# A change to a kernel

A Trainium2 kernel in raw Bass. Each change is traced through the code before it is run; then its result is given, and at the end why.

## The inputs

From the reference program:

~~~python
kernel_name = 'mk_conv_seq_d4_conv_nchw192_85d34d'
~~~

The reference program's inputs, by name, type and shape:

~~~text
x: float32 [4, 192, 56, 56]
L0_conv_bn_gamma: float32 [192]
L0_conv_bn_beta: float32 [192]
L0_conv_qkv_w: float32 [576, 192]
L0_conv_qkv_b: float32 [576]
L0_conv_dm_w: float32 [49, 64, 7, 7]
L0_conv_dm_b: float32 [49]
L0_conv_rel_bias: float32 [49, 6]
L0_conv_proj_w: float32 [192, 192]
L0_conv_proj_b: float32 [192]
L0_conv_c1_w: float32 [768, 192]
L0_conv_c1_b: float32 [768]
L0_conv_c2_w: float32 [192, 768]
L0_conv_c2_b: float32 [192]
L1_conv_wg1: float32 [32, 192]
L1_conv_bn2_g: float32 [32]
L1_conv_bn2_b: float32 [32]
L1_conv_bn2_m: float32 [32]
L1_conv_bn2_v: float32 [32]
L1_conv_wg2: float32 [32, 32]
L1_conv_bg2: float32 [32]
L1_conv_beta: float32 [1]
L1_conv_w1d: float32 [192, 192, 3]
L1_conv_b1d: float32 [192]
L1_conv_bn1_g: float32 [192]
L1_conv_bn1_b: float32 [192]
L1_conv_bn1_m: float32 [192]
L1_conv_bn1_v: float32 [192]
L2_conv_n1g: float32 [192]
L2_conv_n1b: float32 [192]
L2_conv_qkv_w: float32 [576, 192]
L2_conv_qkv_b: float32 [576]
L2_conv_temp: float32 [6, 1, 1]
L2_conv_rpb: float32 [225, 6]
L2_conv_proj_w: float32 [192, 192]
L2_conv_proj_b: float32 [192]
L2_conv_hft_w: float32 [192, 1, 3, 3]
L2_conv_hft_b: float32 [192]
L2_conv_n2g: float32 [192]
L2_conv_n2b: float32 [192]
L2_conv_fc1_w: float32 [768, 192]
L2_conv_fc1_b: float32 [768]
L2_conv_sgn_g: float32 [384]
L2_conv_sgn_b: float32 [384]
L2_conv_sg_w: float32 [384, 1, 3, 3]
L2_conv_sg_b: float32 [384]
L2_conv_fc2_w: float32 [192, 384]
L2_conv_fc2_b: float32 [192]
L3_conv_ln_w: float32 [192]
L3_conv_ln_b: float32 [192]
L3_conv_in_proj_w: float32 [384, 192]
L3_conv_conv_w: float32 [192, 1, 3, 3]
L3_conv_conv_b: float32 [192]
L3_conv_x_proj_w: float32 [4, 20, 192]
L3_conv_dt_proj_w: float32 [4, 192, 12]
L3_conv_dt_proj_b: float32 [4, 192]
L3_conv_A_log: float32 [4, 192, 4]
L3_conv_Ds: float32 [4, 192]
L3_conv_out_norm_w: float32 [192]
L3_conv_out_norm_b: float32 [192]
L3_conv_out_proj_w: float32 [192, 192]
~~~

## The kernel

This version passes the check below. Parts that the changes do not touch are left out, as marked.

~~~python
from contextlib import ExitStack, contextmanager
import concourse.bass as bass
from concourse import mybir
F32 = mybir.dt.float32
BF16 = mybir.dt.bfloat16
ALU = mybir.AluOpType
ACT = mybir.ActivationFunctionType
AX = mybir.AxisListType
B, C, H, W = 4, 192, 56, 56
N = H * W
G = 96
NCH = 7
CH = 8 * W
PW = 62
# ... lines 15 to 17 left out
PLACE = [0, 1, 2, 0, 1, 2, 3]
# ... lines 19 to 33 left out
def before(b, c, n, per=1):
    if isinstance(b, int) and NCH * b + c - n + 1 < 0:
        return 0
    return per * (NCH * b + c - n + 1)
NU = 6
# ... lines 39 to 54 stand in the diff
LOW_Y = [0, 1, 0, 1, 2, 0, 1, 2, 2, 3, 0, 0, 4, 3, 1, 5, 4, 3, 2, 1, 0, 6, 5, 4, 3, 2, 1, 0, 6, 5, 4, 3]
NF = 32
# ... lines 57 to 60 left out
NR = 10
# ... lines 62 to 70 left out
KD, NST, RANK = 4, 4, 12
# ... lines 72 to 92 left out
def before(b, c, n, per=1):
# ... lines 94 to 99 left out
    def sem(name):
        held.append(nc.alloc_semaphore(name))
        return held[-1]
# ... lines 103 to 105 left out
def batchnorm_qkv(nc, x, gamma, beta, qkv_wT, qkv_b, qkvp):
    with ExitStack() as ctx:
        sb = lambda name, shape, dt=F32: ctx.enter_context(nc.sbuf_tensor(name, shape, dt))
        sem = ctx.enter_context(stage_semaphores(nc))
# ... lines 110 to 119 left out
        bias = sb("a_bias", [G, 6])
# ... lines 121 to 133 left out
        product = sem("a_product")
# ... lines 135 to 225 left out
        def _(pe):
# ... lines 227 to 233 left out
            with pe.Fori(0, B) as b:
                for c in range(NCH):
                    for m in range(6):
# ... lines 237 to 245 left out
                        last.then_inc(product, 1)
def window_attention(nc, qkvp, dm_wT, dm_b, rel_bias, sel, onehot, ident, att):
    with ExitStack() as ctx:
# ... lines 249 to 255 stand in the diff
        selt = sb("b_sel", [128, CL, 124], BF16)
        hot = sb("b_hot", [112, NI], BF16)
# ... lines 258 to 270 stand in the diff
        pr = sb("b_pr", [112, NT, 126])
# ... lines 272 to 278 stand in the diff
        pO = pt("b_po")
        ptr = pt("b_ptr")
        pbt = pt("b_pbt", BF16, (128, 1024))
        const_loaded = sem("b_const_loaded")
        cleared = sem("b_cleared")
        weight_step = sem("b_weight_step")
        weight_ready = sem("b_weight_ready")
        bias_ready = sem("b_bias_ready")
# ... lines 287 to 299 stand in the diff
        exp_done = sem("b_exp_done")
        sum_step = sem("b_sum_step")
        prob_ready = sem("b_prob_ready")
        hi_ready = sem("b_hi_ready")
        rest_ready = sem("b_rest_ready")
        mid_ready = sem("b_mid_ready")
# ... lines 306 to 308 left out
        v_turned = sem("b_v_turned")
        v_evac = sem("b_v_evac")
# ... lines 311 to 315 left out
        stored = [sem(f"b_stored{i}") for i in range(2)]
        block = ctx.enter_context(nc.Block())
# ... lines 318 to 325 stand in the diff
            return keep(h), keep(h - 1), keep(h - 2), r
        def groups(x):
            hf, y = divmod(x, 8)
            dp, cp = divmod(y, 4)
            return hf, dp, 2 * cp
        @block.sync
# ... lines 332 to 339 stand in the diff
            def load_v(u):
                if u:
# ... lines 342 to 350 left out
            with nc.allow_non_contiguous_dma(reason="rows of one parity; weights, once"):
                load_head(0)
# ... lines 353 to 361 stand in the diff
                sp.dma_start(selt[:, :, :], sel).then_inc(const_loaded, 16)
                sp.dma_start(hot[:, :], onehot).then_inc(const_loaded, 16)
                sp.dma_start(idf[:, :], ident).then_inc(const_loaded, 16)
                load_v(0)
                for h in range(NH + 2):
                    if h + 1 < NH:
# ... lines 368 to 373 left out
            for i in range(2):
                sp.wait_ge(stored[i], 64 * NH)
        @block.tensor
# ... lines 377 to 418 stand in the diff
                if q == 0:
                    pe.wait_ge(v_loaded, 16 * (u + 1))
# ... lines 421 to 428 left out
            def turn_back(h, q):
                if q == 0:
                    pe.wait_ge(lo_ready, h + 1)
                    pe.wait_ge(mid_ready, h + 1)
# ... lines 433 to 439 left out
            def select(h, x):
                hf, dp, c0 = groups(x)
# ... lines 442 to 448 left out
                for c in range(c0, c0 + 2):
                    for sl in range(2):
                        half = slice(64 * sl, 64 * sl + 64)
# ... lines 452 to 454 left out
            def weigh(h, x):
# ... lines 456 to 464 left out
                for d in range(4):
                    for g in range(ng):
                        t, aa = divmod(4 * s + g, 2)
                        mm = pe.matmul(pO[32 * g:32 * g + 32, 112 * s:112 * s + 112],
                                       vt[:, 14 * hf + 4 * s + g + d, 32 * (h % 4):32 * (h % 4) + 32],
                                       band[hf][:, d, :, t, :, aa, :].rearrange("p c r i -> p r c i"), start=(d == 0), stop=(d == 3))
                mm.then_inc(weighted, 1)
# ... lines 472 to 478 stand in the diff
                    select(hs, SEL_AT.index(r))
                if hs is not None and r in PV_AT:
                    weigh(hs, PV_AT.index(r))
                if hb is not None and r in BACK_AT:
                    turn_back(hb, BACK_AT.index(r))
                if hb is not None and hb % 4 == 0 and r in VT_AT:
                    turn_v(hb // 4, VT_AT.index(r))
# ... lines 486 to 506 stand in the diff
                a.wait_ge(back_turned, 7 * h + q + 1)
                for dp in range(2):
                    last = a.activation(at[:, dp, :, 8 * q:8 * q + 8, :],
                                        pbt[:, 448 * dp:448 * dp + 448].rearrange("p (n c i) -> p c n i", c=CL, i=NI), ACT.Copy)
                last.then_inc(back_evac, 1)
            def values(u, q):
                nj = min(4, 31 - 4 * q)
                a.wait_ge(v_turned, 8 * u + q + 1)
                a.activation(vt[:, 4 * q:4 * q + nj, :], ptr[0:124, 0:128 * nj].rearrange("p (j c) -> p j c", c=128), ACT.Copy).then_inc(v_evac, 1)
            def band_of(h, x):
                hf, dp, c0 = groups(x)
# ... lines 518 to 524 left out
            def finish(h, hf):
                n = 2 * h + hf
                a.wait_ge(weighted, 4 * (n + 1))
                if n >= 2:
                    a.wait_ge(stored[n % 2], 64 * (n // 2))
# ... lines 530 to 621 stand in the diff
                src = ptr[0:112, :].rearrange("p (t r k) -> p t r k", t=4, r=2)[:, 0:nt, :, 0:TAPS]
                mt = mx[:, 8 * tg:8 * tg + 2 * nt]
                v.tensor_reduce(mt.rearrange("p (t r) -> p t r", r=2), src, AX.X, ALU.max).then_inc(max_found, 1)
                v.wait_ge(max_found, 4 * h + tg + 1)
                if tg == 0 and h:
                    v.wait_ge(hi_ready, h)
                v.tensor_tensor(pr[:, 4 * tg:4 * tg + nt, :].rearrange("p t (r k) -> p t r k", k=63)[:, :, :, 0:TAPS], src,
                                mt.rearrange("p (t r o) -> p t r o", r=2, o=1).broadcast_to([112, nt, 2, TAPS]),
                                ALU.subtract).then_inc(centred, 1)
            def normalise(h):
# ... lines 632 to 637 left out
                v.tensor_tensor(ptaps, ptaps, rr[:, :].rearrange("p (t r o) -> p t r o", r=2, o=1).broadcast_to([112, NT, 2, TAPS]),
                                ALU.mult).then_inc(prob_ready, 1)
            part_of = lambda i: px[:, :, :, 14 * i:14 * i + 14].rearrange("p (t r) d k -> p t (r d) k", r=2)
            wide = lambda t: t.rearrange("p t (q k) -> p t q k", k=14)
            def rest(h):
                v.wait_ge(hi_ready, h + 1)
                if h:
                    v.wait_ge(lo_ready, h)
                v.tensor_tensor(wide(res[:, :, :]), wide(pr[:, :, 0:112]), part_of(0), ALU.subtract).then_inc(rest_ready, 1)
            def low(h):
                v.wait_ge(mid_ready, h + 1)
                v.wait_ge(rest_ready, h + 1)
                v.tensor_tensor(part_of(2), wide(res[:, :, :]), part_of(1), ALU.subtract).then_inc(lo_ready, 1)
            def band_of(h, x):
                hf, dp, c0 = groups(x)
# ... lines 653 to 655 left out
                    v.wait_ge(weighted, 8 * h)
# ... lines 657 to 686 stand in the diff
    s = np.zeros((2, 64, CL, 2, PW), mybir.dt.np(BF16))
    for c in range(CL):
        for x in range(PW):
            for e in range(2):
                for part in range(3):
                    if (x - c) % CL < 7:
# ... lines 693 to 699 left out
    return np.tile(np.eye(NI, dtype=mybir.dt.np(BF16)), (2 * CL, 1))
def paired(ap):
    return ap.rearrange("(q t p) n -> q p t n", t=3, p=128)
def mixer(nc, x, att, proj_wT, proj_b, c1_wT, c1_b, c2_wT, c2_b, x1p, xp):
    with ExitStack() as ctx:
        sb = lambda name, shape, dt=F32: ctx.enter_context(nc.sbuf_tensor(name, shape, dt))
        pt = lambda name: ctx.enter_context(nc.psum_tensor(name, [128, 512], F32))
        sem = ctx.enter_context(stage_semaphores(nc))
# ... lines 708 to 725 left out
        cleared = sem("c_cleared")
# ... lines 727 to 745 left out
        slot = {key: 3 * i for i, key in enumerate(turn)}
# ... lines 747 to 860 left out
        def _(v):
# ... lines 862 to 875 left out
            def finish(s):
                q, c = divmod(s, NCH)
                o, k = s % 2, slot["mix", s]
                if s >= 2:
                    v.wait_ge(stored[o], 16 * (s // 2))
                if c == 0 and q:
                    v.wait_ge(pool_stored, 16 * q)
                for t in (0, 2, 1):
                    v.wait_ge(summed, k + place["mix"][t] + 1)
                    v.scalar_tensor_tensor(out[o][:, t, :, 3:3 + W], po[(k + place["mix"][t]) % 4][:, 0:CH].rearrange("p (h w) -> p h w", w=W),
                                           b2[:, t:t + 1], xa[o][:, t, :].rearrange("p (h w) -> p h w", w=W),
                                           ALU.add, ALU.add).then_inc(taken, 1)
                v.wait_ge(taken, k + 3)
                for t in range(3):
                    v.tensor_reduce(pool_sum[:, t, c, :], out[o][:, t, :, 3:3 + W].rearrange("p h (a w) -> p a h w", w=8),
                                    AX.XY, ALU.add).then_inc(pooled, 1)
# ... lines 892 to 896 left out
def channel_gate(nc, x1p, xp, wg1T, bn2, wg2T, bg2, beta, w1T, bn1, basis, chan, ident, gate):
    with ExitStack() as ctx:
        sb = lambda name, shape, dt=F32: ctx.enter_context(nc.sbuf_tensor(name, shape, dt))
        pt = lambda name: ctx.enter_context(nc.psum_tensor(name, [128, 512], F32))
        sem = ctx.enter_context(stage_semaphores(nc))
# ... lines 902 to 905 left out
        p2 = sb("g_p2", [NF, 4])
        vb = sb("g_vb", [NF, 2])
        p1 = sb("g_p1", [G, 2, 5])
        bas = sb("g_bas", [NF, 49])
        ch = sb("g_ch", [G, 2])
        idf = sb("g_idf", [128, 128])
# ... lines 912 to 918 left out
        ones = sb("g_ones", [NF, G])
# ... lines 920 to 940 left out
        product = sem("g_product")
# ... lines 942 to 1009 left out
        def _(a):
# ... lines 1011 to 1014 left out
            for c in range(NCH):
# ... lines 1016 to 1018 left out
                a.activation(act[c % 2][:, :, :], pg[c % 2][0:NF, 0:8 * PW].rearrange("p (h w) -> p h w", w=PW), ACT.Relu,
                             bias=s2[:, 1:2], scale=s2[:, 0:1]).then_inc(activated, 1)
# ... lines 1021 to 1095 left out
def window_inputs(nc, x1p, gate, n1g, n1b, qkv_wT, qkv_b, qkv_rows, temp, tempr, ident, qd, kd, vd):
    with ExitStack() as ctx:
        sb = lambda name, shape, dt=F32: ctx.enter_context(nc.sbuf_tensor(name, shape, dt))
        pt = lambda name, n=1: ctx.enter_context(nc.psum_tensor(name, [128, n, 512], F32))
        sem = ctx.enter_context(stage_semaphores(nc))
# ... lines 1101 to 1112 left out
        idf = sb("q_idf", [128, 128])
# ... lines 1114 to 1134 left out
        cleared = sem("q_cleared")
# ... lines 1136 to 1139 left out
        bias_ready = sem("q_bias_ready")
# ... lines 1141 to 1149 left out
        product = sem("q_product")
# ... lines 1151 to 1161 left out
        rows = lambda t: t.rearrange("(q t p) h w -> q p t (h w)", t=3, p=128)
# ... lines 1163 to 1215 left out
        def _(pe):
# ... lines 1217 to 1227 left out
            def inner(s, t, kk=slice(0, 128)):
                return xs[s % NX][kk, t, :, 3:3 + W]
# ... lines 1230 to 1388 left out
def window_strips(nc, qd, kd, vd, biasT, proj_wT, proj_b, ident, pout):
    with ExitStack() as ctx:
        sb = lambda name, shape, dt=F32: ctx.enter_context(nc.sbuf_tensor(name, shape, dt))
        pt = lambda name, n=1: ctx.enter_context(nc.psum_tensor(name, [128, n, 512], F32))
        sem = ctx.enter_context(stage_semaphores(nc))
# ... lines 1394 to 1400 left out
        idf = sb("d_idf", [128, 128])
        ones = sb("d_ones", [128, 32])
# ... lines 1403 to 1426 left out
        turned = sem("d_turned")
# ... lines 1428 to 1439 left out
        rows = lambda t: t.rearrange("(q t p) h w -> q p t (h w)", t=3, p=128)
# ... lines 1441 to 1604 left out
            def finish(s, t):
                if t == 0 and s >= 2:
                    a.wait_ge(stored[s % 2], 16 * (s // 2))
                a.wait_ge(projected, 3 * s + (2, 3, 2)[t])
                a.activation(out[s % 2][:, t, :], pP[:, (0, 0, 1)[t], 0:ON], ACT.Identity, bias=bp[:, t:t + 1]).then_inc(p_evac, 1)
# ... lines 1610 to 1680 left out
    for odd in range(2):
# ... lines 1682 to 1685 left out
def detail_filter(nc, x1p, gate, pout, hft_w, hft_b, ident, x1):
    with ExitStack() as ctx:
        sb = lambda name, shape, dt=F32: ctx.enter_context(nc.sbuf_tensor(name, shape, dt))
        pt = lambda name: ctx.enter_context(nc.psum_tensor(name, [128, 512], F32))
        sem = ctx.enter_context(stage_semaphores(nc))
        idf = sb("e_idf", [128, 128])
        hw = sb("e_hw", [128, 3, 9])
        hb = sb("e_hb", [128, 3])
# ... lines 1694 to 1707 left out
        pc = [[pt(f"e_pc{i}{t}") for t in range(2)] for i in range(2)]
# ... lines 1709 to 1711 left out
        cleared = sem("e_cleared")
# ... lines 1713 to 1720 left out
        conv_done = sem("e_conv_done")
# ... lines 1722 to 1727 left out
        rows = lambda t: t.rearrange("(q t p) h w -> q p t (h w)", t=3, p=128)
# ... lines 1729 to 1901 left out
def forward_block(nc, x1, n2g, n2b, fc1_wT, fc1_b, sgn_g, sgn_b, sg_w, sg_b, fc2_wT, fc2_b, ident, x3):
    with ExitStack() as ctx:
        sb = lambda name, shape, dt=F32: ctx.enter_context(nc.sbuf_tensor(name, shape, dt))
        pt = lambda name, n=1: ctx.enter_context(nc.psum_tensor(name, [128, n, 512], F32))
        sem = ctx.enter_context(stage_semaphores(nc))
# ... lines 1907 to 1918 left out
        idf = sb("j_idf", [128, 128])
# ... lines 1920 to 1938 left out
        p1 = [pt(f"j_p1{i}") for i in range(3)]
        p2 = [pt(f"j_p2{i}") for i in range(2)]
        par_loaded = sem("j_par_loaded")
        x_loaded = [sem(f"j_x_loaded{i}") for i in range(NX)]
        cleared = sem("j_cleared")
# ... lines 1944 to 1966 left out
        conv_done = sem("j_conv_done")
# ... lines 1968 to 1973 left out
        LAST = NS2 + 4
# ... lines 1975 to 1979 left out
        def inner(q, t, i):
            return zt[q % 3][:, t, 2 + i:18:2, 1:1 + W]
# ... lines 1982 to 2235 left out
            def finish(q, t):
                v.wait_ge(mixed, 3 * q + (1, 3, 2)[t])
                x = xs[q % NX][:, t, :]
                v.scalar_tensor_tensor(x, p2[0 if t < 2 else 1][:, 0, 0:CH], b2v[:, t:t + 1], x, ALU.add, ALU.add).then_inc(finished, 1)
# ... lines 2240 to 2279 left out
        sb = lambda name, shape, dt=F32: ctx.enter_context(nc.sbuf_tensor(name, shape, dt))
        pt = lambda name: ctx.enter_context(nc.psum_tensor(name, [G, 512], F32))
        sem = ctx.enter_context(stage_semaphores(nc))
# ... lines 2283 to 2288 left out
        cb = sb("f_cb", [G, 2])
        lg = sb("f_lg", [G, 2])
# ... lines 2291 to 2562 left out
        sb = lambda name, shape, dt=F32: ctx.enter_context(nc.sbuf_tensor(name, shape, dt))
        pt = lambda name: ctx.enter_context(nc.psum_tensor(name, [G, 512], F32))
        sem = ctx.enter_context(stage_semaphores(nc))
# ... lines 2566 to 2721 left out
        sb = lambda name, shape, dt=F32: ctx.enter_context(nc.sbuf_tensor(name, shape, dt))
        pt = lambda name, n=1: ctx.enter_context(nc.psum_tensor(name, [128, n, 512], F32))
        sem = ctx.enter_context(stage_semaphores(nc))
        wd = sb("s_wd", [RANK, KD, C])
        db = sb("s_db", [128, 3, KD])
        al = sb("s_al", [128, 3, KD * NST])
        dsk = sb("s_dsk", [128, 3, KD])
        dsum = sb("s_dsum", [128, 3])
        idf = sb("s_idf", [128, 128])
# ... lines 2731 to 2908 left out
            def column(q, i, c):
                a.wait_ge(bc_loaded, 32 * (q + 1))
                if q:
                    a.wait_ge(b_spread, UNITS * NSEC * q)
                    a.wait_ge(c_spread, UNITS * NSEC * q)
                a.activation(img(bcc[i][:, span(c)]), turned(bct[i][:, :])[:, 8 * c:8 * c + 8, :], ACT.Copy).then_inc(bcc_ready, 1)
# ... lines 2915 to 3094 left out
    two = lambda a: np.tile(a, (2, 1))
# ... lines 3096 to 3099 left out
        dm_wT=l0["dm_w"].transpose(1, 2, 3, 0), dm_b=l0["dm_b"], rel_bias=l0["rel_bias"], tap_sel=selector(), tap_block=column_block(),
# ... lines 3101 to 3136 left out
~~~

## The check

Each version is built for the chip and then run in the instruction-level simulator with its race detector on. The run must end, and the outputs must be finite and agree with the reference within bounds. A version can fail by a data race, a semaphore race, a deadlock, NaN or inf, wrong values, a read of memory that it has not written, or a refusal by the build. The simulator fills memory that was never written with NaN and refuses most reads of bytes that still belong to an earlier tile.

## Change 1, to the kernel above

~~~diff
--- before.py
+++ after.py
@@ -39,16 +39,15 @@
 TAPS = 49
 NT = 14
 NH = 4 * NU
-SLOTS = 80
-PHASES = (1, 2, 0, 3)
-TX = 30
+SLOTS = 52
+STARTS = (0, 8, 16, 24, 32, 36, 44, 52)
 CL = 8
 NI = 7
-SEL_AT = tuple(range(1, 17, 2)) + tuple(range(20, 36, 2))
-PV_AT = (19, 23, 27, 31, 39, 43, 47, 51)
-TURN_AT = (6, 10, 14, 18)
-BACK_AT = (46, 50, 54, 58, 62, 66, 70)
-VT_AT = (56, 59, 62, 65, 68, 71, 74, 77)
+SEL_AT = tuple(range(0, 32, 2))
+PV_AT = (19, 21, 23, 25, 33, 35, 37, 39)
+TURN_AT = (3, 6, 9, 12)
+BACK_AT = (32, 34, 36, 38, 40, 42, 44)
+VT_AT = (40, 41, 42, 44, 45, 46, 48, 49)
 F = 4 * C
 DCT = 7
 LOW_X = [0, 0, 1, 1, 0, 2, 2, 1, 2, 0, 3, 4, 0, 1, 3, 0, 1, 2, 3, 4, 5, 0, 1, 2, 3, 4, 5, 6, 1, 2, 3, 4]
@@ -249,7 +248,7 @@
         sb = lambda name, shape, dt=F32: ctx.enter_context(nc.sbuf_tensor(name, shape, dt))
         pt = lambda name, dt=F32, shape=(128, 512): ctx.enter_context(nc.psum_tensor(name, list(shape), dt))
         sem = ctx.enter_context(stage_semaphores(nc))
-        wdm = sb("b_wdm", [128, 9, 4, 128])
+        wdm = sb("b_wdm", [128, 13, 4, 113])
         rel = sb("b_rel", [128, 6])
         dmb = sb("b_dmb", [128, 1])
         mapb = sb("b_mapb", [128, 4, 6])
@@ -258,13 +257,20 @@
         idf = sb("b_idf", [128, 128])
         idb = sb("b_idb", [128, 128], BF16)
         qk = sb("b_qk", [128, 31, PW])
-        tb = [sb(f"b_tb{i}", [128, 6, 17, TX]) for i in range(2)]
+        dq = sb("b_dq", [128, 31, PW])
+        dp = sb("b_dp", [128, 31, PW])
+        ca = sb("b_ca", [128, 6, 31, 14])
+        cb = sb("b_cb", [128, 5, 31, 14])
+        ci = sb("b_ci", [128, 31, 15])
         vv = sb("b_v", [128, PW, PW])
         vt = sb("b_vt", [124, 31, 128])
-        mid1 = sb("b_mid1", [113, 14, 28])
-        plus = sb("b_plus", [113, 14, 28])
-        minus = sb("b_minus", [113, 14, 28])
-        lg = [sb(f"b_lg{i}", [128, 28, W]) for i in range(2)]
+        one = sb("b_one", [113, 392])
+        two = sb("b_two", [113, 392])
+        p1 = sb("b_p1", [113, 392])
+        m1 = sb("b_m1", [113, 392])
+        p2 = sb("b_p2", [113, 392])
+        m2 = sb("b_m2", [113, 392])
+        lg = sb("b_lg", [128, 28, W])
         mx = sb("b_mx", [112, 28])
         rs = sb("b_rs", [112, 28])
         rr = sb("b_rr", [112, 28])
@@ -272,7 +278,8 @@
         res = sb("b_res", [112, NT, 112])
         px = sb("b_px", [112, 28, 4, 64], BF16)
         at = sb("b_at", [128, 2, CL, 56, NI], BF16)
-        band = [sb(f"b_band{i}", [124, 4, CL, 7, 2, 2, NI]) for i in range(2)]
+        spare = [sb(f"b_band{i}", [128, 4, CL, 7, 2, 2, NI]) for i in range(2)]
+        band = [t[0:124, :, :, :, :, :, :] for t in spare]
         ot = [sb(f"b_ot{i}", [128, 4, 2, W]) for i in range(2)]
         pc = [pt(f"b_pc{i}") for i in range(2)]
         psel = pt("b_psel", shape=(128, 2, 512))
@@ -287,13 +294,23 @@
         idb_ready = sem("b_idb_ready")
         qk_loaded = sem("b_qk_loaded")
         v_loaded = sem("b_v_loaded")
-        diff_ready = sem("b_diff_ready")
-        plain_ready = sem("b_plain_ready")
+        p_ready = sem("b_p_ready")
+        r_ready = sem("b_r_ready")
+        q_ready = sem("b_q_ready")
+        t_ready = sem("b_t_ready")
+        ones_ready = sem("b_ones_ready")
+        twos_ready = sem("b_twos_ready")
+        zeros_ready = sem("b_zeros_ready")
+        ends_ready = sem("b_ends_ready")
         conv_done = sem("b_conv_done")
-        mid1_ready = sem("b_mid1_ready")
-        pair_ready = sem("b_pair_ready")
-        even_ready = sem("b_even_ready")
-        odd_ready = sem("b_odd_ready")
+        one_copied = sem("b_one_copied")
+        two_copied = sem("b_two_copied")
+        pair1_ready = sem("b_pair1_ready")
+        pair2_ready = sem("b_pair2_ready")
+        joined = sem("b_joined")
+        inner_ready = sem("b_inner_ready")
+        first_ready = sem("b_first_ready")
+        last_ready = sem("b_last_ready")
         turned = sem("b_turned")
         max_found = sem("b_max_found")
         centred = sem("b_centred")
@@ -318,8 +335,11 @@
         qv = qkvp.rearrange("t (n r) (h s) w -> t n s r h w", r=HD, s=2)
         vvd = qkvp[2].rearrange("(u r) h w -> u r (h w)", r=128)
         av = att.rearrange("(n r) (i m) -> n r i m", r=HD, m=2 * W)
-        NWD = 42 + 4 + 3
-        LAST = SLOTS * (NH + 2) + 60
+        NWD = 14 + 4 + 3
+        LAST = SLOTS * (NH + 2)
+        flat = [t[:, :, :, :, :, :, :].rearrange("p d c t r a i -> p (d c t r a i)") for t in spare]
+        raw = flat[0][:, 0:28 * 113].rearrange("p (k a b) -> p k a b", k=7, a=4)
+        dr = dq[:, :, 0:28].rearrange("p h (k j) -> p k h j", k=2)
         def heads(slot):
             h, r = divmod(slot, SLOTS)
             keep = lambda x: x if 0 <= x < NH else None
@@ -332,8 +352,8 @@
         def _(sp):
             def load_head(h):
                 if h:
-                    sp.wait_ge(diff_ready, 2 * h)
-                    sp.wait_ge(plain_ready, 2 * h)
+                    sp.wait_ge(p_ready, 2 * h)
+                    sp.wait_ge(q_ready, 2 * h)
                 for t in range(2):
                     for s in range(2):
                         sp.dma_start(qk[64 * s + 32 * t:64 * s + 32 * t + 32, :, :], qv[t, h, s]).then_inc(qk_loaded, 16)
@@ -353,9 +373,7 @@
                 sp.wait_ge(cleared, 2)
                 for s, r, p0, d0, n in ((0, 0, 0, 0, 4), (1, 1, 0, 0, 4), (1, 0, 0, 1, 3), (0, 1, 1, 1, 3)):
                     for i in range(n):
-                        for x0, x1, o in ((0, 2, 0), (2, 6, 3), (6, 7, 8)):
-                            sp.dma_start(wdm[64 * s:64 * s + 64, o:o + x1 - x0, p0 + i, 64 * r:64 * r + TAPS],
-                                         dm_wT[:, d0 + 2 * i, x0:x1, :]).then_inc(const_loaded, 16)
+                        sp.dma_start(raw[64 * s:64 * s + 64, :, p0 + i, 64 * r:64 * r + TAPS], dm_wT[:, d0 + 2 * i, :, :]).then_inc(const_loaded, 16)
                 for r in range(2):
                     sp.dma_start(rel[64 * r:64 * r + TAPS, :], rel_bias).then_inc(const_loaded, 16)
                     sp.dma_start(dmb[64 * r:64 * r + TAPS, :], dm_b.rearrange("(k o) -> k o", o=1)).then_inc(const_loaded, 16)
@@ -377,42 +395,58 @@
         def _(pe):
             pe.wait_ge(const_loaded, 16 * NWD)
             pe.wait_ge(idb_ready, 1)
-            pe.wait_ge(weight_ready, 2)
-            def product(g, w):
-                a = w // 8 if w < 16 else 2 + (w - 16) // 12
-                first = (0, 8, 16, 28)[a]
-                last = (7, 15, 27, 39)[a]
-                x, p = divmod(w - first, 4)
-                al = PHASES[a]
-                if w == 0:
-                    pe.wait_ge(diff_ready, g + 1)
-                    if g:
-                        pe.wait_ge(even_ready, g)
-                if w == 8 and g:
-                    pe.wait_ge(odd_ready, g)
-                if w == 16:
-                    pe.wait_ge(mid1_ready, g + 1)
-                    pe.wait_ge(plain_ready, g + 1)
-                if w == 28:
-                    pe.wait_ge(pair_ready, g + 1)
-                slot = (al, 5 + al, 4)[x]
-                src, x0 = ((al, 0), (al, 2), (4 if al == 0 else 5, 0))[x]
-                mm = pe.matmul(pc[a % 2][0:113, 0:392], wdm[:, slot, p, 0:113], tb[g % 2][:, src, p:p + 14, x0:x0 + 28],
-                               start=(w == first), stop=(w == last))
-                if w == last:
+            def product(h, w):
+                a = next(i for i in range(7) if w < STARTS[i + 1])
+                n = 7 * h + a
+                half, p = divmod(w - STARTS[a], 4)
+                if w == STARTS[a]:
+                    if h == 0:
+                        pe.wait_ge(weight_ready, (4, 4, 8, 8, 9, 11, 13)[a])
+                    if a == 0:
+                        pe.wait_ge(ones_ready, 4 * (h + 1))
+                        if h:
+                            pe.wait_ge(first_ready, h)
+                    if a == 1 and h:
+                        pe.wait_ge(last_ready, h)
+                    if a == 2:
+                        pe.wait_ge(twos_ready, 4 * (h + 1))
+                        pe.wait_ge(one_copied, h + 1)
+                    if a == 3:
+                        pe.wait_ge(pair1_ready, 2 * (h + 1))
+                    if a == 4:
+                        pe.wait_ge(ends_ready, 2 * (h + 1))
+                        pe.wait_ge(two_copied, h + 1)
+                    if a == 5:
+                        pe.wait_ge(zeros_ready, 2 * (h + 1))
+                        pe.wait_ge(pair2_ready, 2 * (h + 1))
+                    if a == 6:
+                        pe.wait_ge(inner_ready, 4 * (h + 1))
+                rows = slice(p, p + 28)
+                if a == 4:
+                    slot, src = 4, ci[:, rows, 0:14]
+                elif half == 0:
+                    slot, src = a, ca[:, a if a < 4 else a - 1, rows, :]
+                elif a < 6:
+                    slot, src = (7, 8, 9, 10, None, 11)[a], cb[:, min(a, 4), rows, :]
+                else:
+                    slot, src = 12, ci[:, rows, 1:15]
+                mm = pe.matmul(pc[n % 2][0:113, 0:392], wdm[:, slot, p, 0:113], src.rearrange("p h (i c) -> p h c i", c=2),
+                               start=(w == STARTS[a]), stop=(w + 1 == STARTS[a + 1]))
+                if w + 1 == STARTS[a + 1]:
                     mm.then_inc(conv_done, 1)
             def turn(h, tg):
                 if tg == 0:
-                    pe.wait_ge(even_ready, 2 * h + 2)
-                    pe.wait_ge(odd_ready, 2 * h + 2)
-                    if h >= 4:
+                    pe.wait_ge(inner_ready, 4 * (h + 1))
+                    pe.wait_ge(first_ready, h + 1)
+                    pe.wait_ge(last_ready, h + 1)
+                    if h:
                         pe.wait_ge(v_evac, 8 * ((h - 1) // 4 + 1))
                 if 4 * h + tg:
                     pe.wait_ge(centred, 4 * h + tg)
                 for t in range(4 * tg, min(4 * tg + 4, NT)):
                     o = (t - 4 * tg) * 128
                     mm = pe.transpose(ptr[0:112, o:o + 113],
-                                      lg[h % 2][0:113, 2 * t:2 * t + 2, :].rearrange("p a b -> p (a b)"), idf[0:113, 0:113])
+                                      lg[0:113, 2 * t:2 * t + 2, :].rearrange("p a b -> p (a b)"), idf[0:113, 0:113])
                 mm.then_inc(turned, 1)
             def turn_v(u, q):
                 pe.wait_ge(centred, 16 * u + 4)
@@ -472,7 +506,7 @@
             for slot in range(LAST):
                 h, hb, hs, r = heads(slot)
                 if h is not None:
-                    product(2 * h + r // 40, r % 40)
+                    product(h, r)
                 if hb is not None and r in TURN_AT:
                     turn(hb, TURN_AT.index(r))
                 if hs is not None and r in SEL_AT:
@@ -486,21 +520,17 @@
         @block.scalar
         def _(a):
             a.wait_ge(bias_ready, 1)
-            def plain(g):
-                h, s = divmod(g, 2)
-                a.wait_ge(qk_loaded, 64 * (h + 1))
-                if g >= 2:
-                    a.wait_ge(conv_done, 4 * (g - 1))
-                rows = qk[:, 14 * s:14 * s + 17, :]
-                a.activation(tb[g % 2][:, 4, :, :], rows[:, :, 2:PW].rearrange("p h (x e) -> p h e x", e=2)[:, :, 1, :], ACT.Copy)
-                a.activation(tb[g % 2][:, 5, :, 0:28], rows[:, :, 4:60].rearrange("p h (x e) -> p h e x", e=2)[:, :, 0, :], ACT.Copy).then_inc(plain_ready, 1)
-            def first_part(g):
-                a.wait_ge(conv_done, 4 * g + 1)
-                if g:
-                    a.wait_ge(pair_ready, g)
-                h = g // 2
-                a.activation(mid1[:, :, :], pc[0][0:113, 0:392].rearrange("p (a b) -> p a b", b=28), ACT.Identity,
-                             bias=mapb[:, :, :].rearrange("p a b -> p (a b)")[0:113, h:h + 1]).then_inc(mid1_ready, 1)
+            def copy_one(h):
+                a.wait_ge(conv_done, 7 * h + 1)
+                if h:
+                    a.wait_ge(first_ready, h)
+                a.activation(one[:, :], pc[7 * h % 2][0:113, 0:392], ACT.Identity,
+                             bias=mapb[:, :, :].rearrange("p a b -> p (a b)")[0:113, h:h + 1]).then_inc(one_copied, 1)
+            def copy_two(h):
+                a.wait_ge(conv_done, 7 * h + 3)
+                if h:
+                    a.wait_ge(inner_ready, 4 * h)
+                a.activation(two[:, :], pc[7 * h % 2][0:113, 0:392], ACT.Copy).then_inc(two_copied, 1)
             def back(h, q):
                 if q == 0 and h:
                     a.wait_ge(selected, 16 * h)
@@ -530,92 +560,199 @@
                 for rows, s0, s1 in ((128, 0, 3), (64, 3, 4)):
                     a.activation(ot[n % 2][0:rows, s0:s1, :, :].rearrange("p s r (i c) -> p (s r) c i", c=CL),
                                  pO[0:rows, 112 * s0:112 * s1].rearrange("p (q c i) -> p q c i", c=CL, i=NI), ACT.Copy).then_inc(o_evac, 1)
-            plain(0)
             for slot in range(LAST):
                 h, hb, hs, r = heads(slot)
-                if h is not None:
-                    g = 2 * h + r // 40
-                    if r % 40 == 4 and g + 1 < 2 * NH:
-                        plain(g + 1)
-                    if r % 40 == 8:
-                        first_part(g)
+                if h is not None and r == 8:
+                    copy_one(h)
+                if h is not None and r == 24:
+                    copy_two(h)
                 if hs is not None and r - 1 in SEL_AT and SEL_AT.index(r - 1) % 2:
                     band_of(hs, SEL_AT.index(r - 1))
-                if hs is not None and r in (33, 53):
-                    finish(hs, 0 if r == 33 else 1)
-                if hb is not None and r == 22:
+                if hs is not None and r in (27, 41):
+                    finish(hs, 0 if r == 27 else 1)
+                if hb is not None and r == 15:
                     a.wait_ge(centred, 4 * hb + 4)
                     ptaps = pr[:, :, :].rearrange("p t (r k) -> p t r k", k=63)[:, :, :, 0:TAPS]
                     a.activation(ptaps, ptaps, ACT.Exp).then_inc(exp_done, 1)
-                if hb is not None and r in (30, 38):
-                    src = pr[:, :, 0:112] if r == 30 else res[:, :, :]
-                    a.wait_ge(prob_ready if r == 30 else rest_ready, hb + 1)
-                    if r == 30 and hb:
+                if hb is not None and r in (21, 25):
+                    src = pr[:, :, 0:112] if r == 21 else res[:, :, :]
+                    a.wait_ge(prob_ready if r == 21 else rest_ready, hb + 1)
+                    if r == 21 and hb:
                         a.wait_ge(back_turned, 7 * hb)
-                    o = 0 if r == 30 else 14
+                    o = 0 if r == 21 else 14
                     a.activation(px[:, :, :, o:o + 14].rearrange("p (t r) d k -> p t (r d) k", r=2),
-                                 src.rearrange("p t (q k) -> p t q k", k=14), ACT.Copy).then_inc(hi_ready if r == 30 else mid_ready, 1)
+                                 src.rearrange("p t (q k) -> p t q k", k=14), ACT.Copy).then_inc(hi_ready if r == 21 else mid_ready, 1)
                 if hb is not None and r - 2 in BACK_AT:
                     back(hb, BACK_AT.index(r - 2))
                 if hb is not None and hb % 4 == 0 and r - 2 in VT_AT:
                     values(hb // 4, VT_AT.index(r - 2))
         @block.vector
         def _(v):
-            v.memset(wdm[:, :, :, :], 0.0).then_inc(cleared, 1)
+            v.memset(flat[0][:, 0:28 * 113], 0.0).then_inc(cleared, 1)
             v.memset(rel[:, :], 0.0)
             v.memset(dmb[:, :], 0.0).then_inc(cleared, 1)
             v.memset(px[:, :, :, :], 0.0).then_inc(cleared, 1)
             v.memset(pr[:, :, :], 0.0).then_inc(cleared, 1)
             v.wait_ge(const_loaded, 16 * NWD)
             v.wait_ge(cleared, 4)
+            tap = lambda k: raw[:, k, :, :].rearrange("p a b -> p (a b)")
+            put = lambda k: wdm[:, k, :, :].rearrange("p a b -> p (a b)")
+            tmp = [flat[1][:, 452 * i:452 * i + 452] for i in range(6)]
+            def unit_weights():
+                v.tensor_tensor(tmp[0], tap(0), tap(2), ALU.add)
+                v.tensor_tensor(tmp[1], tap(1), tap(3), ALU.add)
+                v.tensor_tensor(tmp[4], tap(4), tap(6), ALU.add)
+                v.tensor_scalar(tmp[5], tap(5), -1.0 / 6, None, ALU.mult).then_inc(weight_step, 1)
+                v.wait_ge(weight_step, 1)
+                v.tensor_scalar(tmp[2], tmp[1], -1.0 / 9, None, ALU.mult)
+                v.tensor_scalar(tmp[3], tmp[1], 1.0 / 3, None, ALU.mult).then_inc(weight_step, 1)
+                v.wait_ge(weight_step, 2)
+                v.scalar_tensor_tensor(put(0), tmp[0], -1.0 / 9, tmp[2], ALU.mult, ALU.add).then_inc(weight_ready, 1)
+                v.scalar_tensor_tensor(put(1), tmp[0], 1.0 / 3, tmp[3], ALU.mult, ALU.subtract).then_inc(weight_ready, 1)
+                v.scalar_tensor_tensor(put(7), tmp[4], -1.0 / 6, tmp[5], ALU.mult, ALU.add).then_inc(weight_ready, 1)
+                v.scalar_tensor_tensor(put(8), tmp[4], -1.0 / 6, tmp[5], ALU.mult, ALU.subtract).then_inc(weight_ready, 1)
+            def double_weights():
+                v.wait_ge(weight_ready, 4)
+                v.scalar_tensor_tensor(tmp[0], tap(2), 4.0, tap(0), ALU.mult, ALU.add)
+                v.scalar_tensor_tensor(tmp[1], tap(3), 4.0, tap(1), ALU.mult, ALU.add)
+                v.scalar_tensor_tensor(tmp[4], tap(6), 4.0, tap(4), ALU.mult, ALU.add)
+                v.tensor_scalar(tmp[5], tap(5), 1.0 / 12, None, ALU.mult).then_inc(weight_step, 1)
+                v.wait_ge(weight_step, 3)
+                v.tensor_scalar(tmp[2], tmp[1], 1.0 / 30, None, ALU.mult)
+                v.tensor_scalar(tmp[3], tmp[1], 1.0 / 18, None, ALU.mult).then_inc(weight_step, 1)
+                v.wait_ge(weight_step, 4)
+                v.scalar_tensor_tensor(put(2), tmp[0], 1.0 / 60, tmp[2], ALU.mult, ALU.add).then_inc(weight_ready, 1)
+                v.scalar_tensor_tensor(put(3), tmp[0], -1.0 / 36, tmp[3], ALU.mult, ALU.add).then_inc(weight_ready, 1)
+                v.scalar_tensor_tensor(put(9), tmp[4], 1.0 / 24, tmp[5], ALU.mult, ALU.add).then_inc(weight_ready, 1)
+                v.scalar_tensor_tensor(put(10), tmp[4], 1.0 / 24, tmp[5], ALU.mult, ALU.subtract).then_inc(weight_ready, 1)
+            def other_weights():
+                v.wait_ge(weight_ready, 8)
+                v.scalar_tensor_tensor(tmp[0], tap(3), -0.5, tap(2), ALU.mult, ALU.add).then_inc(weight_step, 1)
+                v.wait_ge(weight_step, 5)
+                v.scalar_tensor_tensor(tmp[1], tmp[0], -0.5, tap(1), ALU.mult, ALU.add).then_inc(weight_step, 1)
+                v.wait_ge(weight_step, 6)
+                v.scalar_tensor_tensor(tmp[2], tmp[1], -0.5, tap(0), ALU.mult, ALU.add).then_inc(weight_step, 1)
+                v.wait_ge(weight_step, 7)
+                v.tensor_scalar(put(4), tmp[2], -32.0 / 45, None, ALU.mult).then_inc(weight_ready, 1)
+                v.tensor_scalar(put(5), tap(0), 0.5, None, ALU.mult).then_inc(weight_ready, 1)
+                v.tensor_scalar(put(11), tap(4), 0.25, None, ALU.mult).then_inc(weight_ready, 1)
+                v.tensor_copy(put(6), tap(3)).then_inc(weight_ready, 1)
+                v.tensor_copy(put(12), tap(6)).then_inc(weight_ready, 1)
+            halves = (slice(0, 16), slice(16, 31))
+            every = lambda t, x, n=14: t[:, :, x:x + 4 * n - 3:4]
+            def fourths(h):
+                v.wait_ge(qk_loaded, 64 * (h + 1))
+                if h:
+                    v.wait_ge(twos_ready, 4 * h)
+                    v.wait_ge(zeros_ready, 2 * h)
+                    v.wait_ge(ends_ready, 2 * h)
+                for k in halves:
+                    v.scalar_tensor_tensor(dp[:, k, 0:60], qk[:, k, 0:60], -4.0, qk[:, k, 2:62], ALU.mult, ALU.add).then_inc(p_ready, 1)
+            def ones(h):
+                v.wait_ge(p_ready, 2 * (h + 1))
+                if h:
+                    v.wait_ge(ones_ready, 4 * h)
+                    v.wait_ge(twos_ready, 4 * h)
+                    v.wait_ge(zeros_ready, 2 * h)
+                    v.wait_ge(ends_ready, 2 * h)
+                    v.wait_ge(conv_done, 7 * (h - 1) + 2)
+                v.scalar_tensor_tensor(dr[:, 0, :, :], every(dp, 1), 0.5, every(dp, 2), ALU.mult, ALU.add).then_inc(r_ready, 1)
+                v.scalar_tensor_tensor(dr[:, 1, :, :], every(dp, 2), 0.5, every(dp, 3), ALU.mult, ALU.add).then_inc(r_ready, 1)
+                v.tensor_tensor(cb[:, 0, :, :], every(dp, 6), every(dp, 5), ALU.add).then_inc(ones_ready, 1)
+                v.tensor_tensor(cb[:, 1, :, :], every(dp, 6), every(dp, 5), ALU.subtract).then_inc(ones_ready, 1)
+                v.wait_ge(r_ready, 2 * (h + 1))
+                v.tensor_tensor(ca[:, 0, :, :], dr[:, 1, :, :], dr[:, 0, :, :], ALU.add).then_inc(ones_ready, 1)
+                v.tensor_tensor(ca[:, 1, :, :], dr[:, 1, :, :], dr[:, 0, :, :], ALU.subtract).then_inc(ones_ready, 1)
+            def steps(h):
+                v.wait_ge(qk_loaded, 64 * (h + 1))
+                if h:
+                    v.wait_ge(twos_ready, 4 * h)
+                    v.wait_ge(zeros_ready, 2 * h)
+                    v.wait_ge(ends_ready, 2 * h)
+                    v.wait_ge(t_ready, 2 * h)
+                v.wait_ge(ones_ready, 4 * (h + 1))
+                for k in halves:
+                    v.tensor_tensor(dq[:, k, 0:60], qk[:, k, 2:62], qk[:, k, 0:60], ALU.subtract).then_inc(q_ready, 1)
+            def twos(h):
+                v.wait_ge(q_ready, 2 * (h + 1))
+                v.wait_ge(ones_ready, 4 * (h + 1))
+                if h:
+                    v.wait_ge(conv_done, 7 * (h - 1) + 4)
+                for k in halves:
+                    v.scalar_tensor_tensor(dp[:, k, 0:56], dq[:, k, 0:56], 0.5, dq[:, k, 1:57], ALU.mult, ALU.add).then_inc(t_ready, 1)
+                v.scalar_tensor_tensor(cb[:, 2, :, :], every(dq, 5), 2.0, every(dq, 6), ALU.mult, ALU.add).then_inc(twos_ready, 1)
+                v.scalar_tensor_tensor(cb[:, 3, :, :], every(dq, 5), -2.0, every(dq, 6), ALU.mult, ALU.add).then_inc(twos_ready, 1)
+                v.wait_ge(t_ready, 2 * (h + 1))
+                v.scalar_tensor_tensor(ca[:, 2, :, :], every(dp, 1), 2.0, every(dp, 2), ALU.mult, ALU.add).then_inc(twos_ready, 1)
+                v.scalar_tensor_tensor(ca[:, 3, :, :], every(dp, 1), -2.0, every(dp, 2), ALU.mult, ALU.add).then_inc(twos_ready, 1)
+            def zeros(h):
+                v.wait_ge(t_ready, 2 * (h + 1))
+                if h:
+                    v.wait_ge(conv_done, 7 * (h - 1) + 6)
+                v.scalar_tensor_tensor(cb[:, 4, :, :], every(dq, 4), -4.0, every(dq, 6), ALU.mult, ALU.add).then_inc(zeros_ready, 1)
+                v.scalar_tensor_tensor(ca[:, 4, :, :], every(dp, 0), -4.0, every(dp, 2), ALU.mult, ALU.add).then_inc(zeros_ready, 1)
+            def ends(h):
+                if h:
+                    v.wait_ge(conv_done, 7 * h)
+                v.scalar_tensor_tensor(ci[:, :, :], every(dq, 1, 15), -4.0, every(dq, 3, 15), ALU.mult, ALU.add).then_inc(ends_ready, 1)
+                v.scalar_tensor_tensor(ca[:, 5, :, :], every(dp, 1), -4.0, every(dp, 3), ALU.mult, ALU.add).then_inc(ends_ready, 1)
+            got = lambda h, a: pc[(7 * h + a) % 2][0:113, 0:392]
+            sevens = lambda t: t.rearrange("p (a i) -> p a i", i=NI)
+            column = lambda h, e: lg[0:113, :, :].rearrange("p h (t e i) -> p (h t) e i", t=2, e=4)[:, :, e, :]
+            def pair1(h):
+                v.wait_ge(one_copied, h + 1)
+                v.wait_ge(conv_done, 7 * h + 2)
+                if h:
+                    v.wait_ge(inner_ready, 4 * h)
+                    v.wait_ge(last_ready, h)
+                v.tensor_tensor(p1[:, :], one[:, :], got(h, 1), ALU.add).then_inc(pair1_ready, 1)
+                v.tensor_tensor(m1[:, :], one[:, :], got(h, 1), ALU.subtract).then_inc(pair1_ready, 1)
+            def pair2(h):
+                v.wait_ge(two_copied, h + 1)
+                v.wait_ge(conv_done, 7 * h + 4)
+                if h:
+                    v.wait_ge(joined, 4 * h)
+                v.tensor_tensor(p2[:, :], two[:, :], got(h, 3), ALU.add).then_inc(pair2_ready, 1)
+                v.tensor_tensor(m2[:, :], two[:, :], got(h, 3), ALU.subtract).then_inc(pair2_ready, 1)
+            def join(h):
+                v.wait_ge(pair1_ready, 2 * (h + 1))
+                v.wait_ge(pair2_ready, 2 * (h + 1))
+                v.tensor_tensor(one[:, :], p1[:, :], p2[:, :], ALU.add).then_inc(joined, 1)
+                v.scalar_tensor_tensor(two[:, :], m2[:, :], 2.0, m1[:, :], ALU.mult, ALU.add).then_inc(joined, 1)
+                v.wait_ge(joined, 4 * h + 2)
+                v.scalar_tensor_tensor(p1[:, :], p2[:, :], 4.0, p1[:, :], ALU.mult, ALU.add).then_inc(joined, 1)
+                v.scalar_tensor_tensor(m1[:, :], m2[:, :], 8.0, m1[:, :], ALU.mult, ALU.add).then_inc(joined, 1)
+            def inner(h):
+                v.wait_ge(conv_done, 7 * h + 5)
+                v.wait_ge(joined, 4 * (h + 1))
+                if h:
+                    v.wait_ge(turned, 4 * h)
+                v.scalar_tensor_tensor(column(h, 1), sevens(got(h, 4)), -0.5, sevens(two[:, :]), ALU.mult, ALU.add).then_inc(inner_ready, 1)
+                v.scalar_tensor_tensor(column(h, 2), sevens(got(h, 4)), 0.25, sevens(p1[:, :]), ALU.mult, ALU.add).then_inc(inner_ready, 1)
+                v.tensor_tensor(one[:, :], got(h, 4), one[:, :], ALU.add).then_inc(inner_ready, 1)
+                v.scalar_tensor_tensor(m1[:, :], got(h, 4), -0.125, m1[:, :], ALU.mult, ALU.add).then_inc(inner_ready, 1)
+            def first(h):
+                v.wait_ge(conv_done, 7 * h + 6)
+                v.wait_ge(inner_ready, 4 * (h + 1))
+                v.tensor_tensor(column(h, 0), sevens(got(h, 5)), sevens(one[:, :]), ALU.add).then_inc(first_ready, 1)
+            def last(h):
+                v.wait_ge(conv_done, 7 * h + 7)
+                v.wait_ge(inner_ready, 4 * (h + 1))
+                v.tensor_tensor(column(h, 3), sevens(got(h, 6)), sevens(m1[:, :]), ALU.add).then_inc(last_ready, 1)
+            unit_weights()
+            fourths(0)
+            ones(0)
+            double_weights()
+            steps(0)
+            twos(0)
+            other_weights()
             v.tensor_copy(idb[:, :], idf[:, :]).then_inc(idb_ready, 1)
             v.tensor_copy(px[:, :, :, 42:42 + NI].rearrange("p n d k -> p (n d) k"),
                           hot[:, :].rearrange("p (o k) -> p o k", o=1).broadcast_to([112, 112, NI])).then_inc(idb_ready, 1)
             for i in range(4):
-                last = v.tensor_scalar(mapb[:, i, :], rel[:, :], dmb[:, 0:1], None, ALU.add)
-            last.then_inc(bias_ready, 1)
-            ends = tb[1][:, :, :, :].rearrange("p a b c -> p (a b c)")[:, 0:1024].rearrange("p (o n) -> p o n", o=2)
-            tap = lambda k: wdm[:, k:k + 6:5, :, :].rearrange("p o a b -> p o (a b)")
-            v.tensor_tensor(ends, tap(0), tap(3), ALU.add).then_inc(weight_step, 1)
-            v.tensor_scalar(tap(1), tap(1), 0.5, None, ALU.mult).then_inc(weight_step, 1)
-            v.wait_ge(weight_step, 2)
-            v.scalar_tensor_tensor(tap(2), ends, 0.5, tap(1), ALU.mult, ALU.subtract).then_inc(weight_ready, 1)
-            v.wait_ge(weight_ready, 1)
-            v.scalar_tensor_tensor(tap(1), ends, 0.5, tap(1), ALU.mult, ALU.add).then_inc(weight_ready, 1)
-            def differences(g):
-                h, s = divmod(g, 2)
-                v.wait_ge(qk_loaded, 64 * (h + 1))
-                if g >= 2:
-                    v.wait_ge(conv_done, 4 * (g - 1))
-                if g == 1:
-                    v.wait_ge(weight_ready, 2)
-                rows = qk[:, 14 * s:14 * s + 17, :].rearrange("p h (x e) -> p h e x", e=2)
-                even = lambda o: rows[:, :, 0, o:o + TX]
-                odd = lambda o: rows[:, :, 1, o:o + TX]
-                t = tb[g % 2]
-                v.tensor_tensor(t[:, 1, :, :], odd(0), even(1), ALU.add)
-                v.tensor_tensor(t[:, 2, :, :], even(1), odd(0), ALU.subtract)
-                v.tensor_tensor(t[:, 0, :, :], even(0), even(1), ALU.subtract)
-                v.tensor_tensor(t[:, 3, :, :], odd(1), odd(0), ALU.subtract).then_inc(diff_ready, 1)
-            def halves(g):
-                m2 = pc[1][0:113, 0:392].rearrange("p (a b) -> p a b", b=28)
-                v.wait_ge(mid1_ready, g + 1)
-                v.wait_ge(conv_done, 4 * g + 2)
-                if g:
-                    v.wait_ge(even_ready, g)
-                    v.wait_ge(odd_ready, g)
-                v.tensor_tensor(plus[:, :, :], mid1[:, :, :], m2, ALU.add)
-                v.tensor_tensor(minus[:, :, :], mid1[:, :, :], m2, ALU.subtract).then_inc(pair_ready, 1)
-            def logit(g, e):
-                h, s = divmod(g, 2)
-                v.wait_ge(conv_done, 4 * g + 3 + e)
-                v.wait_ge(pair_ready, g + 1)
-                if h >= 2:
-                    v.wait_ge(turned, 4 * (h - 1))
-                put = lg[h % 2][0:113, 14 * s:14 * s + 14, :].rearrange("p h (c i) -> p h c i", i=NI)[:, :, e::2, :]
-                by = lambda t: t.rearrange("p a (i c) -> p a c i", i=NI)
-                got = pc[e][0:113, 0:392].rearrange("p (a b) -> p a b", b=28)
-                v.tensor_tensor(put, by((minus if e else plus)[:, :, :]), by(got), ALU.add).then_inc(odd_ready if e else even_ready, 1)
+                mapped = v.tensor_scalar(mapb[:, i, :], rel[:, :], dmb[:, 0:1], None, ALU.add)
+            mapped.then_inc(bias_ready, 1)
+            v.wait_ge(weight_ready, 13)
             def centre(h, tg):
                 nt = min(4, NT - 4 * tg)
                 v.wait_ge(turned, 4 * h + tg + 1)
@@ -657,30 +794,42 @@
                 v.wait_ge(selected, 16 * h + x + 1)
                 v.tensor_scalar(band[hf][:, 2 * dp:2 * dp + 2, c0:c0 + 2, :, :, :, :].rearrange("p d c t r a i -> p d (c t r a i)"),
                                 psel[0:124, :, 0:392], 0.0, None, ALU.max).then_inc(band_even, 1)
-            differences(0)
             for slot in range(LAST):
                 h, hb, hs, r = heads(slot)
                 if hb is not None and r == 1:
-                    logit(2 * hb + 1, 1)
+                    last(hb)
                 if hs is not None and r - 1 in SEL_AT and SEL_AT.index(r - 1) % 2 == 0:
                     band_of(hs, SEL_AT.index(r - 1))
                 if h is not None:
-                    g = 2 * h + r // 40
-                    if r % 40 == 4 and g + 1 < 2 * NH:
-                        differences(g + 1)
-                    if r % 40 == 17:
-                        halves(g)
-                    if r % 40 == 29:
-                        logit(g, 0)
-                    if r == 41:
-                        logit(2 * h, 1)
+                    if r == 6:
+                        zeros(h)
+                    if r == 10:
+                        ends(h)
+                    if r == 17:
+                        pair1(h)
+                    if r == 33:
+                        pair2(h)
+                        join(h)
+                    if r == 37:
+                        inner(h)
+                    if r == 46:
+                        first(h)
+                    if h + 1 < NH:
+                        if r == 39:
+                            fourths(h + 1)
+                        if r == 42:
+                            ones(h + 1)
+                        if r == 47:
+                            steps(h + 1)
+                        if r == 49:
+                            twos(h + 1)
                 if hb is not None and r - 2 in TURN_AT:
                     centre(hb, TURN_AT.index(r - 2))
-                if hb is not None and r == 26:
+                if hb is not None and r == 18:
                     normalise(hb)
-                if hb is not None and r == 34:
+                if hb is not None and r == 23:
                     rest(hb)
-                if hb is not None and r == 42:
+                if hb is not None and r == 27:
                     low(hb)
 def selector():
     import numpy as np
~~~

### Trace

1. Hunks in order.
 - Constants: period 80 to 52, STARTS, new SEL/PV/TURN/BACK/VT slots.
 - Buffers: wdm [13,4,113]; tb, mid1, plus and minus go; dq, dp, ca, cb, ci and one, two, p1, m1, p2, m2 come; lg becomes single; band is cut from spare [128,...].
 - Semaphores: 16 new replace 6. NWD 49 to 21, LAST, views flat/raw/dr.
 - SP: load_head waits on p_ready and q_ready; weights go to raw in 14 DMAs.
 - PE: product and turn. ACT: copy_one and copy_two, moved slots.
 - DVE: weight transforms, fourths..ends, pair1..last, new slots.

2. SBUF bytes per partition. wdm 23504, rel+dmb+mapb 124, selt 1984, hot 14, idf+idb 768, qk 7688, dq+dp 15376, ca 10416, cb 8680, ci 1860, vv 15376, vt 15872, six temporaries 9408, lg 6272, mx/rs/rr 336, pr 7056, res 6272, px 14336, at 12544, spare 50176, ot 3584. Sum 211646. The Trainium skill gives about 208 KiB = 212992 usable. Rounding each tensor to 32 B adds about 300. It fits with roughly 1 KiB left. Ten extra semaphores are small against the 256 on the core, of which some are reserved.

3. Constants load. 4+4+3+3 = 14 weight DMAs, 4 for rel/dmb, 3 others: 21 = NWD. raw is 7*4*113 = 3164 of 6272 elements, memset before `sp.wait_ge(cleared, 2)`. Columns 49..63 and unused p entries are zero, and each `put(k)` fills all 452, so no unwritten weight is read.

4. Weight chain. weight_step reaches 1,2 (unit), 3,4 (double), 5,6,7 (other), each waited before its consumer. tmp reuse follows `wait_ge(weight_ready, 4)` and 8. Completions reach 4 with slots 0,1,7,8; 8 with 2,3,9,10; 9 with 4; 11 with 5,11; 13 with 6,12. The PE tuple (4,4,8,8,9,11,13) matches. Could ACT or DVE overwrite raw (band 0) or tmp (band 1) early? band_of follows `selected`, issued after PE waited for 13; closed.

5. Algebra, taps 0-3 at points 0,1,-1,2,-2,-1/2,inf. Derivative products are 2,-9,3,60,-36,-45/32; weights use 0.5,-1/9,1/3,1/60,-1/36,-32/45. Taps 4-6 at 0,±1,±2,inf: 4,-6,-6,24,24; weights use .25,-1/6,-1/6,1/24,1/24. Odd-term signs: put(3) has -tmp0/36 + tmp1/18, correct for -2; put(10) subtracts t5/12, correct.

6. Data transforms. With shift S, dp=(S²-4)q, dr=(S+.5)dp at 1 and 2, so ca0/ca1 = S(S±1)(S+.5)(S²-4). cb0/cb1 are the same at offset 4 without (S+.5). Then dq=(S²-1)q, dp=(S+.5)dq, ca2/ca3 use 2·dp1 ± form, cb2/cb3 use dq5,dq6. ca4=-4dp0+dp2, cb4=-4dq4+dq6, ca5=-4dp1+dp3, ci=-4dq1+dq3; ci column 0:14 serves -1/2, and 1:15 serves infinity at offset 4. All match. Highest reads: dp 58 of 60, dq 3+56=59 of 60, second dp 55 of 56. In bounds.

7. Output. y0 = p1+p2+g4+g5; y1 = m1+2m2-.5g4; y2 = p1+4p2+.25g4; y3 = m1+8m2-.125g4+g6. join, inner, first and last compute these. The bias sits in product 0, which enters both p1 and m1 once, so every column gets it once. Layout: source `(i c)->c i` yields w = 8i+4c+e; lg's `(t e i)` places it at (4t+e)*7+i, the old (c i) order.

8. PSUM pc, n=7h+a, bank n%2. Reuse: a=0 waits first_ready h (reader of a=5), a=1 last_ready h (a=6), a=2 one_copied, a=3 pair1_ready 2(h+1), a=4 two_copied, a=5 pair2_ready, a=6 inner_ready 4(h+1). Each bank's reader has finished before its next write. Example h=1: n=7, bank 1, previous user n=5, read by first(0). No collision remains. ACT and DVE reads: copy_two uses bank 7h%2 while pair1 uses the other; pair1 itself waits for one_copied. One start per bank group, stops at w=7,15,23,31,35,43,51.

9. Input hazards. qk is refilled after p_ready and q_ready 2h, its only readers. fourths overwrites dp after twos_ready 4h, zeros_ready 2h, ends_ready 2h. ones writes dr inside dq; old dq readers are covered by the same waits, and steps waits ones_ready 4(h+1) before overwriting dr. twos rewrites dp after ones_ready. ca/cb against PE: conv_done 7(h-1)+2, +4, +6, and 7h for ci/ca5. The reading matmuls are a≤1, a≤3, a≤5, a≤6: enough.

10. Temporaries. copy_one waits first_ready h; join writes one after pair1_ready. Is `p1` in place racing its read in the first join line? `wait_ge(joined, 4*h+2)` stands between. copy_two waits inner_ready 4h (reader of two). pair1 waits inner_ready 4h and last_ready h; pair2 waits joined 4h. lg: inner waits turned 4h; turn waits inner, first and last.

11. Progress, period h middle. PE a=0 needs DVE slots 42 and 46 of the previous period. a=1 (slot 8) needs DVE slot 1. a=2 (16) needs ACT 8 and DVE 49 before. a=3 (24) needs DVE 17, a=4 (32) needs ACT 24 and DVE 10, a=5 (36) needs DVE 33, a=6 (44) needs DVE 37. Reverse: DVE 17 needs PE 15, 33 needs 31, 37 needs 35, 46 needs 43; ACT 8 needs PE 7, ACT 24 needs PE 23. No cycle. First period: the prologue waits only on loads and itself. Last: last(23) runs at slot 52*24+1, LAST=1352 covers finish at 41.

12. Moved tail. turns 3,6,9,12 against centre 5,8,11,14; exp 15, normalise 18, hi 21, rest 23, mid 25, low 27, turn_back 32: ordered with waits. weigh index 3 at 25, finish at 27; index 7 at 39, finish at 41. Select 30 ends before back at 34, with `selected, 16*h`. turn_v slots 40..49 against values 42..51: PE 41 may stall for ACT 42, but ACT 42 needs only PE 40. ptr reuse: `if h:` v_evac 8 guards h=1. vt is overwritten after v_turned, issued after weigh at 39, and PE completes matmuls in order. Inner waits of select, weigh and turn_v are left out and unchanged.

13. Operands. Each DVE instruction has one PSUM tensor at most and same-quadrant starts; no GpSimd. Local `dp` in groups users does not clash with tensor dp. Partition 113 rows are all written.

14. Weighing. No fault is found. The riskiest access is dr inside dq, closed by `v.wait_ge(ones_ready, 4 * (h + 1))`; remaining risk is the thin SBUF margin and fp32 rounding of the larger transform. The forecast is a pass.

Verdict before the run: it passes the check (chance of passing: 84 in 100).

### Result

The version passed the check. It also gave the right result on a Trainium2 chip.

## Why change 1 passed

A near version failed with a data race:

~~~text
PsumBankConflict: PSUM bank conflict (core 0): PE WRITE(b_ptr) and the earlier Activation READ(b_ptr) both use PSUM bank 5, partitions 0-31, and nothing orders them: the earlier instruction is Activation instruction #114 and engine PE is only synchronized with Activation instructions through #113.
Prior Instruction I-10083 : ACT Activation wait:S[b_v_turned]>=8 out=[dt.float32@b_vt_set+3584:[[3968, 124], [1, 384]]] in=[dt.float32@b_ptr_set:[[512, 124], [1, 384]], 0, 1, 0] func=ActivationFunctionType.Copy  update:S[b_v_evac]++1
[cut]
~~~

From that version to this one:

~~~diff
--- before.py
+++ after.py
@@ -440,5 +440,5 @@
                     pe.wait_ge(first_ready, h + 1)
                     pe.wait_ge(last_ready, h + 1)
-                    if h >= 4:
+                    if h:
                         pe.wait_ge(v_evac, 8 * ((h - 1) // 4 + 1))
                 if 4 * h + tg:
~~~

`ptr` is shared by `turn`, which writes logit transposes, and `turn_v`, whose results ACT copies out in `values`. With `VT_AT` ending at 49, `values(0, 7)` runs at ACT slot 51. `turn(1, 0)` follows on PE at slot 3 of the next 52-slot period. The line that orders them is `pe.wait_ge(v_evac, 8 * ((h - 1) // 4 + 1))`, which for h = 1 asks for 8, all eight evacuations of unit 0.

The near version guards it with `if h >= 4:`, so turns 1 to 3 skip it. Its message names an ACT read of `b_ptr` waiting for `b_v_turned` >= 8, 384 columns wide. That is `values(0, 7)`, since `min(4, 31 - 28)` is 3 blocks of 128. The PE write is not identified by instruction; likely it is the first transpose of `turn(1, 0)`. The other waits in `turn` are on DVE work and did not cover that last ACT copy. The rule comes from the message: a PE write must be ordered after an earlier ACT read of the same bank and 32-partition quadrant.

The old schedule passed with `if h >= 4:`. Its first turn stood at slot 6, after the select at slot 5, which likely waited for ACT's band copy at slot 4, issued after `values(0, 7)`. The waits inside `select` are left out. The new turn at slot 3 precedes the select at slot 4.

The trace in hindsight. The forecast was right. Step 12 reached the line that the near version isolates: "`if h:` v_evac 8 guards h=1". It closed it in half a sentence, and step 14 ranked `dr` inside `dq` as the riskiest access instead; the wait quoted there does hold. The SBUF sum recounts to 211646, leaving about 1,200 bytes before rounding, and the accepted build settles that doubt. The passing check and the right chip result also settle the rounding doubt of step 14. Step 12 left the inner waits of `select`, `weigh` and `turn_v` unseen, so its PE and ACT progress claim rests partly on left-out lines.

To carry over. When a schedule is shortened and two kinds of work share a PSUM bank, recheck the first iterations that a guard such as `if h >= 4:` exempts from the evacuation wait. An order that other waits supplied by slot distance may be gone.
